# A change to a kernel

A Trainium2 kernel in raw Bass. Each change is traced through the code before it is run; then its result is given, and at the end why.

## The inputs

The reference program's inputs, by name, type and shape:

~~~text
L0_attn_a_x: float32 [1, 2048, 128]
L0_attn_a_Wq: float32 [128, 128]
L0_attn_a_Wk: float32 [128, 128]
L0_attn_a_Wv: float32 [128, 128]
L0_attn_b_Wq: float32 [128, 128]
L0_attn_b_bq: float32 [128]
L0_attn_b_Wk: float32 [128, 128]
L0_attn_b_bk: float32 [128]
L0_attn_b_Wv: float32 [128, 128]
L0_attn_b_bv: float32 [128]
L0_attn_b_Wp: float32 [128, 128]
L0_attn_b_bp: float32 [128]
L0_ffn_Wr: float32 [128, 8]
L0_ffn_br: float32 [8]
L0_ffn_W1: float32 [8, 128, 512]
L0_ffn_b1: float32 [8, 512]
L0_ffn_W2: float32 [8, 512, 128]
L0_ffn_b2: float32 [8, 128]
L1_attn_a_in_proj_w: float32 [512, 128]
L1_attn_a_conv_w: float32 [256, 1, 4]
L1_attn_a_conv_b: float32 [256]
L1_attn_a_x_proj_w: float32 [64, 256]
L1_attn_a_dt_proj_w: float32 [256, 64]
L1_attn_a_dt_proj_b: float32 [256]
L1_attn_a_A_log: float32 [256]
L1_attn_a_D: float32 [256]
L1_attn_a_out_proj_w: float32 [128, 256]
L1_attn_b_W_DQ: float32 [128, 32]
L1_attn_b_b_DQ: float32 [32]
L1_attn_b_W_UQ: float32 [32, 1024]
L1_attn_b_b_UQ: float32 [1024]
L1_attn_b_W_DKV: float32 [128, 32]
L1_attn_b_b_DKV: float32 [32]
L1_attn_b_W_UK: float32 [32, 1024]
L1_attn_b_b_UK: float32 [1024]
L1_attn_b_W_UV: float32 [32, 1024]
L1_attn_b_b_UV: float32 [1024]
L1_attn_b_W_QR: float32 [32, 256]
L1_attn_b_b_QR: float32 [256]
L1_attn_b_W_KR: float32 [128, 32]
L1_attn_b_b_KR: float32 [32]
L1_attn_b_W_O: float32 [1024, 128]
L1_attn_b_b_O: float32 [128]
L1_ffn_kernel: float32 [128, 128]
L1_ffn_bias: float32 [128]
L1_ffn_a: float32 [128, 16]
L1_ffn_b: float32 [16, 128]
L2_attn_a_W_in: float32 [128, 512]
L2_attn_a_conv_w: float32 [256, 1, 3]
L2_attn_a_conv_b: float32 [256]
L2_attn_a_W_B: float32 [256, 16]
L2_attn_a_W_C: float32 [256, 16]
L2_attn_a_A: float32 [16]
L2_attn_a_D: float32 [256]
L2_attn_a_W_out: float32 [256, 128]
L2_attn_b_wq: float32 [16, 128, 8]
L2_attn_b_bq: float32 [16, 1, 8]
L2_attn_b_wk: float32 [16, 128, 8]
L2_attn_b_bk: float32 [16, 1, 8]
L2_attn_b_wv: float32 [16, 128, 8]
L2_attn_b_bv: float32 [16, 1, 8]
L2_attn_b_wo: float32 [128, 128]
L2_attn_b_bo: float32 [128]
L2_ffn_wi: float32 [512, 128]
L2_ffn_bi: float32 [512]
L2_ffn_wo: float32 [128, 512]
L2_ffn_bo: float32 [128]
L2_ffn_lora_A: float32 [8, 16, 128]
L2_ffn_lora_B: float32 [8, 512, 16]
L2_ffn_gate_w: float32 [8, 128]
L2_ffn_gate_b: float32 [8]
L3_attn_a_Wq: float32 [128, 128]
L3_attn_a_Wk: float32 [128, 128]
L3_attn_a_Wv: float32 [128, 128]
L3_attn_a_Wkl: float32 [128, 128]
L3_attn_a_Wvl: float32 [128, 128]
L3_attn_a_haar_Wk: float32 [4, 8, 8]
L3_attn_a_haar_Wv: float32 [4, 8, 8]
L3_attn_a_haar_scale: float32 [4]
L3_attn_a_Wg: float32 [128, 256]
L3_attn_a_bg: float32 [128]
L3_attn_a_Wgo: float32 [1, 128]
L3_attn_a_bgo: float32 [1]
L3_attn_a_Wo: float32 [128, 128]
L3_attn_a_bo: float32 [128]
L3_attn_b_w_qkv: float32 [128, 384]
L3_attn_b_w_out: float32 [128, 128]
L3_attn_b_b_out: float32 [128]
L3_attn_b_mask_logits: float32 [5]
L3_ffn_gate_w: float32 [128, 8]
L3_ffn_gate_b: float32 [8]
L3_ffn_w1: float32 [8, 128, 512]
L3_ffn_b1: float32 [8, 512]
L3_ffn_w2: float32 [8, 512, 128]
L3_ffn_b2: float32 [8, 128]
~~~

## The kernel

This version passes the check below. Parts that the changes do not touch are left out, as marked.

~~~python
from contextlib import ExitStack
import numpy as np
import concourse.bass as bass
from concourse import mybir
F32 = mybir.dt.float32
BF16 = mybir.dt.bfloat16
ACT = mybir.ActivationFunctionType
ALU = mybir.AluOpType
AX = mybir.AxisListType
P = 128
T = 2048
D = 128
NT = T // P
CW = 512
NC = T // CW
# ... lines 16 to 20 left out
def tile(i):
    return slice(i * P, (i + 1) * P)
# ... lines 23 to 39 left out
    def sb(self, name, shape, dt=F32):
        return self.stack.enter_context(self.nc.sbuf_tensor(f"{self.name}_{name}", shape, dt))
    def ps(self, name, shape, dt=F32):
        return self.stack.enter_context(self.nc.psum_tensor(f"{self.name}_{name}", shape, dt))
# ... lines 44 to 49 left out
def residual_and_norm(g, pairs=None, bias=None, first=False, jobs=(), jobs_ready=None, tables_in=None, heads=None, router=None):
# ... lines 51 to 53 left out
    with Stage(g, "norm") as st:
# ... lines 55 to 67 left out
        turned, first_done, first_less, second_done, second_less, third_done, v_ready, v_done, ones_done = (st.sem(n) for n in (
            "turned", "first_done", "first_less", "second_done", "second_less", "third_done", "v_ready", "v_done", "ones_done"))
# ... lines 70 to 85 left out
        def evict_on_act(act, n):
            c, job, _who, _k = steps[n]
            act.wait_ge(summed, n + 1)
            act.activation(job.out[:, chunk(c)], ring[n % 4][0:job.out.shape[0], :], job.func or ACT.Identity,
# ... lines 90 to 101 left out
        def of(tiles, n):
            return tiles[n % 2][:, chunk(n // 2)]
        def part(a, n):
            return parts[n % 2][a][:, chunk(n // 2)]
        def first_part(act, n):
            if heads.turned is not None:
                act.wait_ge(turned, n + 1)
                act.activation(part(0, n), of(heads.rest, n), ACT.Identity).then_inc(first_done, 1)
            else:
                act.wait_ge(summed, n + 1)
                b = steps[n][1].bias
                act.activation(part(0, n), ring[n % 4][:], ACT.Identity, bias=0.0 if b is None else b).then_inc(first_done, 1)
        def less_first(dve, n):
            dve.wait_ge(first_done, n + 1)
            rest = of(heads.rest, n)
# ... lines 117 to 125 left out
        def second_part(act, n):
            act.wait_ge(on_dve if heads.turned is None else first_less, n + 1)
            act.activation(part(1, n), of(heads.rest, n), ACT.Identity).then_inc(second_done, 1)
        def less_second(dve, n):
            dve.wait_ge(second_done, n + 1)
            rest = of(heads.rest, n)
# ... lines 132 to 136 left out
        with nc.Block() as block:
            @block.tensor
            def _(pe):
# ... lines 140 to 200 left out
                for i in range(NT if heads is not None else 0):
                    ins = pe.matmul(v_banks[i // TPC][:, tile(i % TPC)], nT[:, tile(i)], heads.Wv, start=True, stop=True)
                    if i % TPC == TPC - 1:
                        ins.then_inc(v_ready, 1)
# ... lines 205 to 207 left out
            def _(dve):
# ... lines 209 to 249 left out
                if not last:
# ... lines 251 to 283 left out
                    for c in range(NC if heads is not None and heads.bv is not None else 0):
                        dve.wait_ge(v_ready, c + 1)
                        b = heads.bv.rearrange("p (h d) -> p h d", d=DH).unsqueeze(1).to_broadcast([P, TPC, HEADS, DH])
# ... lines 287 to 293 left out
            def _(pool):
                for c in range(NC if bias is not None else 0):
                    x = X[:, chunk(c)].rearrange("p (t d) -> p t d", d=D)
                    pool.tensor_tensor(x, x, bias.unsqueeze(1).to_broadcast([P, TPC, D]), ALU.add).then_inc(biased, 1)
# ... lines 298 to 301 left out
                def turn(n):
                    pool.wait_ge(on_dve, 2 * n + 2)
                    pool.tensor_tensor(of(heads.rest, n), of(heads.rest, n), of(heads.turned, n), ALU.add).then_inc(turned, 1)
                def third_part(n):
                    pool.wait_ge(second_less, n + 1)
                    pool.tensor_copy(part(2, n), of(heads.rest, n)).then_inc(third_done, 1)
# ... lines 308 to 324 left out
            def _(act):
# ... lines 326 to 329 left out
                def normalize(c):
# ... lines 331 to 333 left out
                    for k, i in enumerate(others(c)):
                        act.activation(centred[:, c % 2, tile(k)], X[:, tile(i)], ACT.Identity, bias=minus_mean[:, i:i + 1]).then_inc(centred_ready, 1)
# ... lines 336 to 338 left out
                    for k, i in enumerate(others(c)):
                        act.wait_ge(centred_ready, len(others(0)) * c + k + 1)
                        act.activation(xn[:, c % 2, tile(i % TPC)], centred[:, c % 2, tile(k)], ACT.Identity, scale=rstd[:, i:i + 1]).then_inc(act_xn_ready, 1)
                def turn_out(c):
                    act.wait_ge(fwd_ready, c + 1)
                    act.activation(nT[:, chunk(c)], fwd[c % 2][:], ACT.Identity).then_inc(nT_ready, 1)
                if not last:
# ... lines 346 to 363 left out
                    act.activation(nT[:, T - CW:T - HALF], tail[0][:, 0:HALF], ACT.Identity).then_inc(nT_ready, 1)
# ... lines 365 to 379 left out
                    for c in range(NC if heads is not None and heads.bv is None else 0):
                        act.wait_ge(v_ready, c + 1)
                        act.activation(heads.Vt[:, c * TPC:(c + 1) * TPC, :, 0:DH],
                                       v_banks[c][:].rearrange("p (t h d) -> p t h d", t=TPC, d=DH), ACT.Identity).then_inc(v_done, 1)
# ... lines 384 to 397 left out
def project(g, name, jobs, weights):
    nc = g.nc
    NB = 8
    with Stage(g, name) as st:
# ... lines 402 to 409 left out
        with nc.Block() as block:
# ... lines 411 to 423 left out
            def _(act):
                act.wait_ge(weights, 16)
                for n, (c, job, who, _k) in enumerate(steps):
                    if who == "act":
                        act.wait_ge(summed, n + 1)
                        M = job.out.shape[0]
                        act.activation(job.out[:, chunk(c)], banks[n % NB][0:M, :], job.func or ACT.Identity,
# ... lines 431 to 443 left out
def first_attention(g):
    nc, nT, yT, W = g.nc, g.nT, g.yT, g.W
    with Stage(g, "running_sum") as st:
# ... lines 447 to 449 left out
        v_ready, ones_ready, dve_done = st.sem("v_ready"), st.sem("ones_ready"), st.sem("dve_done")
        with nc.Block() as block:
            @block.tensor
            def _(pe):
                pe.wait_ge(g.loaded["L0a"], 16)
                for c in range(NC):
                    pe.matmul(banks[c][:], W["L0a_Wv"], nT[:, chunk(c)], start=True, stop=True).then_inc(v_ready, 1)
            @block.vector
            def _(dve):
                ch = Chain(dve, dve_done)
                ch.link(dve.memset(ones[:], 1.0))
                for c in range(NC):
                    dve.wait_ge(v_ready, c + 1)
# ... lines 463 to 470 left out
NF = FFN // P
# ... lines 472 to 477 left out
def route(g, mode):
    nc, W, v = g.nc, g.W, g.logits
    rows = {"gates": 24, "mask": 8, "pair": 19}[mode]
    with Stage(g, "route") as st:
# ... lines 482 to 490 left out
        def wide(m):
            return m[:].unsqueeze(2).to_broadcast([P, NT, E_N])
        with nc.Block() as block:
# ... lines 494 to 508 left out
            def _(act):
# ... lines 510 to 514 left out
                for c in range(NC if need_f else 0):
                    act.wait_ge(turned_ready, c + 1)
                    act.activation(g.gateT_f[:, chunk(c)], turned_f[c % 2][:], ACT.Identity).then_inc(f_copied, 1)
# ... lines 518 to 561 left out
def experts(g, weights, name, b2, selector):
# ... lines 563 to 565 left out
    STEPS = NC * NF
    TURN = 2 * STEPS
    SLOTS, LAG = 4, 2
    with Stage(g, "experts") as st:
# ... lines 570 to 578 left out
        with nc.Block() as block:
            @block.sync
            def _(sp):
                for p in range(2):
                    sp.dma_start(wbuf[p][:], dram[p * P:(p + 1) * P, :]).then_inc(w_in[p], 16)
                with sp.Fori(1, E_N // 2) as k:
                    for p in range(2):
                        sp.wait_ge(w2_done, k * TURN - TURN + STEPS * (p + 1))
                        sp.dma_start(wbuf[p][:], dram[bass.ds(k * (2 * P) + p * P, P), :]).then_inc(w_in[p], 16)
            @block.tensor
            def _(pe):
                pe.wait_ge(weights, 16)
                for c in range(NC):
                    pe.matmul(acc[c][:], b2, g.gateT_f[:, chunk(c)], start=True, stop=False, skip_group_check=True)
                with pe.Fori(0, E_N // 2) as k:
                    for n in range(TURN + LAG):
                        if n < TURN:
                            p, c, f = n // STEPS, n // NF % NC, n % NF
# ... lines 597 to 608 left out
                        if n >= LAG:
                            m = n - LAG
                            p, c, f = m // STEPS, m // NF % NC, m % NF
                            pe.wait_ge(hg_ready, k * TURN + (m + 1))
                            pe.matmul(acc[c][:], wbuf[p][:, FFN + f * D:FFN + (f + 1) * D], hg[m % SLOTS][:],
                                      start=False, stop=False, skip_group_check=True).then_inc(w2_done, 1)
                for c in range(NC):
                    pe.matmul(acc[c][:], g.zeros_bf[0:1, 0:P], g.zeros_bf[0:1, :], start=False, stop=True,
                              skip_group_check=True).then_inc(acc_ready, 1)
            @block.scalar
            def _(act):
                with act.Fori(0, E_N // 2) as k:
                    for n in range(TURN):
                        p, f = n // STEPS, n % NF
# ... lines 623 to 625 left out
                        if n % STEPS == 0:
# ... lines 627 to 630 left out
                for c in range(0, NC, 2):
                    act.wait_ge(acc_ready, c + 1)
                    act.activation(yT[:, chunk(c)], acc[c][:], ACT.Identity).then_inc(y_done, 1)
# ... lines 634 to 655 left out
HEADS, DH = 16, 8
# ... lines 657 to 697 left out
class HeadRows:
# ... lines 699 to 711 left out
    def fill_keys(self, eng):
        for k in self.ks:
            eng.dma_start(k[self.fill_at:self.fill_at + 3, :].rearrange("p (n k) -> p n k", k=FILL),
                          self.fill.unsqueeze(1).to_broadcast([3, T // FILL, FILL])).then_inc(self.filled, 16)
# ... lines 716 to 729 left out
def load_queries(g, eng, h, a, q_rows, arrived, halves=(0, 1)):
    part = g.scratch["q_parts"][a:a + 1, h * DH:(h + 1) * DH, :]
    n, at = 3 - a, (0, 3, 5)[a] * DH
    for low in (HIGH * x for x in halves):
        eng.dma_start(q_rows[low + at:low + at + n * DH, :], part.to_broadcast([n, DH, T])).then_inc(arrived, 16)
# ... lines 735 to 738 left out
def load_small(g, sp, h, q_rows, k_rows, arrived):
    q_dram, k_dram = g.scratch["q_parts"], g.scratch["k_parts"]
    rows = slice(h * DH, (h + 1) * DH)
    sp.dma_start(q_rows[SIX:HIGH, :], q_dram[4:5, rows, :].to_broadcast([2, DH, T])).then_inc(arrived, 16)
# ... lines 743 to 748 left out
def head_loop(g, Vt, attnT, rows, causal):
    nc = g.nc
    groups, S = exp_steps(causal)
# ... lines 752 to 770 left out
    with Stage(g, "heads") as st:
        sps = [st.ps(f"sps{i}", [P, CW]) for i in range(SB)]
        mps = [st.ps(f"mps{i}", [P, 2 * CW]) for i in range(2)]
# ... lines 774 to 807 left out
        with nc.Block() as block:
# ... lines 809 to 868 left out
            def _(pe):
                def max_pass(xs):
                    for x in xs:
# ... lines 872 to 877 left out
                        for b in range(0, w, CW):
                            n = min(CW, w - b)
                            low = HIGH if b and h else 0
                            ins = pe.matmul(mps[x % 2][:, b:b + n], qs[h % SETS][low:low + SIX, tile(i)],
# ... lines 882 to 885 left out
                    for x in xs:
                        _i, _half, w, diag = units[x % U]
                        if diag:
                            pe.matmul(mps[x % 2][:, w - P:w], g.ident_bf[:], g.mask_q[:], start=False, stop=True).then_inc(mx_ready, 1)
# ... lines 890 to 908 left out
                def product(h, s):
# ... lines 910 to 917 left out
                    for n, j, c, off, place in groups[s]:
                        row = 32 * (c if place < NC else place - NC)
                        p = pslot[(h * S + n) % PS][:, 0:CW - off]
                        if causal and (s == 0 or place >= NC):
                            at = (SECOND.index(j) * HEADS + h) * (SECOND_AT + ROW) + (SECOND_AT if s == 0 else 0)
                            ins = pe.matmul(ops[row:row + SECOND_AT + ROW, off:CW], v_flat[:, at:at + SECOND_AT + ROW], p, start=(s == 0),
                                            stop=True, tile_position=(0, row), skip_group_check=True)
                        else:
                            ins = pe.matmul(ops[row:row + ROW, off:CW], Vt[:, j, h, :], p, start=(s == 0), stop=(causal or s == NG - 1),
                                            tile_position=(0, row), skip_group_check=causal)
# ... lines 928 to 956 left out
                for a in range(A):
                    at = (a % 4) * (CW // 2)
                    pe.matmul(mps[a // 4][:, at:at + CW // 2], spread[:, a, :], z[:], start=True, stop=True).then_inc(spread_done, 1)
            @block.scalar
            def _(act):
                def copy_max(h):
# ... lines 963 to 966 left out
                    act.activation(mT[h % 2][:], sps[e % SB][:, 0:P // 2].bitcast(BF16)[0:3 * NT, :], ACT.Identity).then_inc(ex_done, 1)
                def copy_out(h):
# ... lines 969 to 971 left out
                    act.activation(osb[h % 2][:], ops[:], ACT.Identity).then_inc(o_copied, 1)
                for n, t in enumerate(rows.twice):
                    act.activation(t[:], rows.q[n + 1][:], ACT.Identity, scale=2.0).then_inc(doubled, 1)
# ... lines 975 to 996 left out
            def _(dve):
# ... lines 998 to 1008 left out
                for x in range(HEADS * U):
# ... lines 1010 to 1016 left out
                    dve.tensor_reduce(mx[h % 2][:, i, half:half + 1], mps[x % 2][:, 0:w], AX.X, ALU.max).then_inc(mx_taken, 1)
# ... lines 1018 to 1029 left out
                for c in range(NC):
                    dve.wait_ge(spread_done, 2 * c + 2)
                    dve.tensor_tensor(attnT[:, chunk(c)], attnT[:, chunk(c)], mps[c // 2][:, (c % 2) * CW:(c % 2 + 1) * CW],
# ... lines 1033 to 1085 left out
                    ps = product.ps("ps", [P, 2, P])
# ... lines 1087 to 1149 left out
def causal_inputs(g, xi, acc, u, e):
    nc, W, ready = g.nc, g.W, g.loaded["L1a"]
    K = 4
    with Stage(g, "causal_in") as st:
        both = st.sb("both", [P, 2, DI])
# ... lines 1155 to 1164 left out
        with nc.Block() as block:
# ... lines 1166 to 1185 left out
            def _(act):
                def tap(c):
                    for i in range(2):
                        act.activation(acc[i][:, chunk(c)], xi[i][:, c * CW:(c + 1) * CW], ACT.Identity,
# ... lines 1190 to 1195 left out
                def copy_sizes(c):
                    for i in range(2):
# ... lines 1198 to 1200 left out
                        act.activation(acc[i][:, chunk(c)], dt_ps[n % len(dt_ps)][:], ACT.Identity,
# ... lines 1202 to 1206 left out
                act.activation(both[:], both_ps[:], ACT.Identity).then_inc(both_copied, 1)
# ... lines 1208 to 1269 left out
def clipped_scan(g, e, u_both, states):
    nc = g.nc
    with Stage(g, "clipped") as st:
# ... lines 1273 to 1283 left out
        with nc.Block() as block:
            @block.scalar
            def _(act):
                for i in range(2):
                    act.activation(ep[:, i], e[:, i].rearrange("p b t -> p t b"), ACT.Identity).then_inc(e_there, 1)
                    act.activation(up[:, i], u_both[:, i, :].rearrange("p (b t) -> p t b", t=BLK), ACT.Identity).then_inc(u_there, 1)
                act.wait_ge(bound_done, 1)
                for i in range(2):
                    for kind, out in enumerate((low, high)):
                        act.activation(out[:, i], bound[:, kind, i].rearrange("p t b -> p b t"), ACT.Identity).then_inc(bound_there, 1)
            @block.vector
            def _(dve):
# ... lines 1296 to 1311 left out
                for t in range(BLK):
                    shape = [P, 2, 2, NBLK]
                    if t:
                        ch.link(dve.tensor_tensor(bound[:, :, :, t], bound[:, :, :, t - 1], ep[:, :, t].unsqueeze(1).to_broadcast(shape), ALU.mult))
                    ch.link(dve.tensor_tensor(bound[:, :, :, t], bound[:, :, :, t], up[:, :, t].unsqueeze(1).to_broadcast(shape), ALU.add))
# ... lines 1317 to 1320 left out
                while d < NBLK:
                    n = NBLK - d
                    old, new = factor[level % 2], factor[1 - level % 2]
                    ch.link(dve.tensor_tensor(tmp[:, :, :, 0:n], maps[:, :, :, 0:n], old[:, :, d:].unsqueeze(1).to_broadcast([P, 3, 2, n]), ALU.mult))
                    ch.link(dve.tensor_tensor(tmp[:, :, :, 0:n], tmp[:, :, :, 0:n], maps[:, 0:1, :, d:].to_broadcast([P, 3, 2, n]), ALU.add))
                    ch.link(dve.tensor_tensor(tmp[:, 1:3, :, 0:n], tmp[:, 1:3, :, 0:n], maps[:, 1:2, :, d:].to_broadcast([P, 2, 2, n]), ALU.max))
                    ch.link(dve.tensor_tensor(tmp[:, 1:3, :, 0:n], tmp[:, 1:3, :, 0:n], maps[:, 2:3, :, d:].to_broadcast([P, 2, 2, n]), ALU.min))
# ... lines 1328 to 1334 left out
                for i in range(2):
                    s = states[i][:].rearrange("p (b t) -> p b t", t=BLK)
                    ch.link(dve.tensor_tensor(e[:, i], e[:, i], start[:, i, 0:NBLK].unsqueeze(2).to_broadcast([P, NBLK, BLK]), ALU.mult))
# ... lines 1338 to 1376 left out
N_STATE = 16
def state_layer(g):
    nc, W, ready = g.nc, g.W, g.loaded["L2a"]
    K = 3
    with Stage(g, "ssm_mem") as mem:
# ... lines 1382 to 1385 left out
        state, product = mem.sb("state", [N_STATE, T]), mem.sb("product", [N_STATE, T])
        residual_and_norm(g, *g.pending, jobs=[Job(xi[i][:, 1:1 + T], [(W["L2a_in"][:, i * P:(i + 1) * P], g.nT)]) for i in range(2)]
                + [Job(z[i], [(W["L2a_in"][:, DI + i * P:DI + (i + 1) * P], g.nT)], None, ACT.Silu) for i in range(2)], jobs_ready=ready)
        with Stage(g, "scan") as st:
# ... lines 1390 to 1393 left out
            with nc.Block() as block:
                @block.scalar
                def _(act):
                    def tap(c):
                        for i in range(2):
                            act.activation(acc[i][:, chunk(c)], xi[i][:, c * CW:(c + 1) * CW], ACT.Identity,
# ... lines 1400 to 1437 left out
                def _(dve):
# ... lines 1439 to 1448 left out
                    def scan(c):
# ... lines 1450 to 1452 left out
                        dve.tensor_tensor_scan(state[:, chunk(c)], g.decay[:, 0:1].to_broadcast([N_STATE, CW]), bps[c % 2][0:N_STATE, :],
                                               0.0 if c == 0 else state[:, c * CW - 1:c * CW], ALU.mult, ALU.add).then_inc(state_done, 1)
                        dve.wait_ge(state_done, c + 1)
                        dve.wait_ge(c_ready, c + 1)
                        dve.tensor_tensor(product[:, chunk(c)], state[:, chunk(c)], cps[c % 2][0:N_STATE, :], ALU.mult).then_inc(product_done, 1)
# ... lines 1458 to 1478 left out
def lora_experts(g):
# ... lines 1480 to 1482 left out
    with Stage(g, "lora") as st:
# ... lines 1484 to 1490 left out
        (a_ready, a_copied, e_ready, am_ready, v_ready, v_copied, first_in, first_out, both_in, both_out, hs_ready, hs_used,
         o_ready, y_ready) = (st.sem(n) for n in (
             "a_ready", "a_copied", "e_ready", "am_ready", "v_ready", "v_copied", "first_in", "first_out", "both_in", "both_out",
             "hs_ready", "hs_used", "o_ready", "y_ready"))
        with nc.Block() as block:
            @block.tensor
            def _(pe):
                def enter(c):
# ... lines 1499 to 1503 left out
                    pe.matmul(vps[:], g.pair_sum[:], g.gateT[:, chunk(c)], start=True, stop=True).then_inc(v_ready, 1)
# ... lines 1505 to 1521 left out
                def change(u):
# ... lines 1523 to 1526 left out
                    pe.matmul(hps[u % BANKS][:], W["L2f_B"][:, f * P:(f + 1) * P], am[1][:, chunk(c)], start=False, stop=True,
                              skip_group_check=True).then_inc(both_in, 1)
# ... lines 1529 to 1555 left out
            def _(act):
                def leave(c):
                    act.wait_ge(a_ready, c + 1)
                    act.activation(aT[:, chunk(c)], aps[:], ACT.Identity).then_inc(a_copied, 1)
                    act.wait_ge(v_ready, c + 1)
                    act.activation(val[:, chunk(c)], vps[:], ACT.Identity).then_inc(v_copied, 1)
# ... lines 1562 to 1606 left out
def latent_attention(g):
    nc, W, ready, nT = g.nc, g.W, g.loaded["L1b"], g.nT
    with Stage(g, "mla_mem") as mem:
# ... lines 1610 to 1615 left out
        with Stage(g, "mla_loop_mem") as lm:
# ... lines 1617 to 1621 left out
            with Stage(g, "mla_prep") as st:
# ... lines 1623 to 1626 left out
                v_ready, g_ready, b_ready, done = (st.sem(n) for n in ("v_ready", "g_ready", "b_ready", "done"))
                A, size = W["L2a_A"], st.sb("size", [N_STATE, 1])
                sized, on_act, soft = st.sem("sized"), st.sem("on_act"), st.sem("soft")
                with nc.Block() as block:
                    @block.tensor
                    def _(pe):
                        for i in range(NT):
                            ins = pe.matmul(vps[:, i, :], nT[:, tile(i)], W["L1b_Wk"][:, 0:DC], start=True, stop=True)
                        ins.then_inc(v_ready, 1)
# ... lines 1636 to 1643 left out
                        for h in range(MLA_H):
                            ins = pe.matmul(yps[:], W["L1b_bUV"][:, h:h + 1].to_broadcast([P, P]), wo[:, h, :], start=(h == 0), stop=(h == MLA_H - 1))
# ... lines 1646 to 1652 left out
                    def _(dve):
# ... lines 1654 to 1658 left out
                        dve.wait_ge(v_ready, 1)
                        dve.tensor_tensor(Vt[:, :, 0:DC], vps[:], W["L1b_bkv"].unsqueeze(1).to_broadcast([P, NT, DC]), ALU.add)
# ... lines 1661 to 1681 left out
def latent_head_loop(g, cq, keys, mrow, minus, Vt, L, pc):
    nc = g.nc
    S = NT * 2
# ... lines 1685 to 1690 left out
    with Stage(g, "latent_heads") as st:
# ... lines 1692 to 1745 left out
        with nc.Block() as block:
# ... lines 1747 to 1858 left out
            def _(act):
                def take_query(h, c):
                    act.wait_ge(q_ready, NC * h + c + 1)
                    act.activation(qc[h % 2][:, chunk(c)], query_bank(h, c)[:], ACT.Identity).then_inc(q_copied, 1)
                def copy_max(h):
# ... lines 1864 to 1866 left out
                    act.activation(mT[h % 2][:], tps, ACT.Identity).then_inc(m_copied, 1)
# ... lines 1868 to 1950 left out
WINDOW = 64
SLOT = 256
WIDE = P + WINDOW
LEVELS = 4
def load_nine(g, sp, h, q_rows, k_rows, arrived):
    q_dram, k_dram = g.scratch["q_parts"], g.scratch["k_parts"]
    rows = slice(h * DH, (h + 1) * DH)
    for a in range(3):
        at = slice(3 * DH * a, 3 * DH * (a + 1))
        sp.dma_start(q_rows[at, :], q_dram[a:a + 1, rows, :].to_broadcast([3, DH, T])).then_inc(arrived, 16)
# ... lines 1961 to 1964 left out
def local_head_loop(g, Vt, attnT, rows_of):
    nc = g.nc
    G = NC
# ... lines 1968 to 1971 left out
    with Stage(g, "local_heads") as st:
        sps = [st.ps(f"sps{i}", [P, TPC, SLOT]) for i in range(2)]
        mps = st.ps("mps", [P, TPC, SLOT])
# ... lines 1975 to 1993 left out
        with nc.Block() as block:
# ... lines 1995 to 2036 left out
            def _(pe):
                def max_group(n):
# ... lines 2039 to 2044 left out
                    for c in (0, 2):
                        pe.matmul(mps[:, c:c + 2, 0:WIDE], g.ident_bf[:], masks["query_first" if n % G == c == 0 else "query"][:],
                                  start=True, stop=False)
                    for c in range(TPC):
                        i = TPC * x + c
                        own = slice(WINDOW if i == 0 else 0, WIDE)
                        ins = pe.matmul(mps[:, c, own], q[0:PAIRS * DH, tile(i)], k[0:PAIRS * DH, max(P * i - WINDOW, 0):P * (i + 1)],
# ... lines 2052 to 2113 left out
            def _(act):
                def copy_max(h):
# ... lines 2116 to 2118 left out
                    act.activation(mT[h % 2][:], turn_place(h), ACT.Identity).then_inc(m_copied, 1)
                def copy_out(h):
# ... lines 2121 to 2123 left out
                    act.activation(osb[h % 2][:], ops[h % 2][:], ACT.Identity).then_inc(o_copied, 1)
# ... lines 2125 to 2139 left out
            def _(dve):
                for o in ops:
                    dve.memset(o[:], 0.0).then_inc(dve_cleared, 1)
                for n in range(N):
# ... lines 2144 to 2147 left out
                    dve.tensor_reduce(m[h % 2][:, TPC * x:TPC * (x + 1)], mps[:, :, 0:WIDE], AX.X, ALU.max).then_inc(mx_taken, 1)
# ... lines 2149 to 2156 left out
def phi_halves(act, e, r, x, low_ready, exp_ready, n):
    act.activation(e, x, ACT.Relu, scale=-1.0).then_inc(low_ready, 1)
    act.activation(r, x, ACT.Relu)
    act.wait_ge(low_ready, n + 1)
    act.activation(e, e, ACT.Exp, scale=-1.0).then_inc(exp_ready, 1)
def phi(dve, out, e, r, exp_ready, rounded, done, n):
    dve.wait_ge(exp_ready, n + 1)
    dve.tensor_scalar(e, e, -1.0, None, ALU.add).then_inc(rounded, 1)
    dve.wait_ge(rounded, n + 1)
    dve.scalar_tensor_tensor(out, e, 1.0, r, ALU.add, ALU.add).then_inc(done, 1)
CALLS = LEVELS + 1
STEPS = CALLS * NT
PAIRS_AT_ONCE = NT // 2
VH = DH * HEADS
RING = 5
def global_inputs(g, qp, qtok, ntok, Wc, w):
    nc, nT, W = g.nc, g.nT, g.W
    with Stage(g, "global_in") as st:
# ... lines 2175 to 2179 left out
        (summed, turned, low_ready, exp_ready, rounded, q_done, n_copied, made, w_copied, q_turned, qtok_copied, share, share_exp) = (
            st.sem(n) for n in ("summed", "turned", "low_ready", "exp_ready", "rounded", "q_done", "n_copied", "made", "w_copied",
                                "q_turned", "qtok_copied", "share", "share_exp"))
        with nc.Block() as block:
            @block.tensor
            def _(pe):
# ... lines 2186 to 2191 left out
                    ins.then_inc(turned, 1)
                for level in range(LEVELS):
                    if level % 2 == 0:
                        pe.wait_ge(n_copied, level // 2 + 1)
                    for x, (base, haar) in enumerate((("L3a_WkO", 2 * level), ("L3a_WvO", 2 * level + 1))):
                        at = 2 * (level % 2) + x
                        ins = pe.matmul(nps[level // 2][:, tile(at)], W[base], W["L3a_haar"][:, tile(haar)], start=True, stop=True)
                    ins.then_inc(made, 1)
                for c in range(NC):
                    pe.wait_ge(q_done, c + 1)
                    for i in range(TPC):
                        ins = pe.transpose(qps[c][:, tile(i)], qp[:, tile(TPC * c + i)], g.ident[:])
                    ins.then_inc(q_turned, 1)
            @block.scalar
            def _(act):
                for c in range(NC):
                    act.wait_ge(summed, c + 1)
                    if c >= 2:
                        act.wait_ge(q_done, c - 1)
                    phi_halves(act, e[c % 2][:], r[c % 2][:], qps[c][:], low_ready, exp_ready, c)
                act.wait_ge(share, 2)
                act.activation(w[:], w[:], ACT.Exp).then_inc(share_exp, 1)
                for c in range(NC):
                    act.wait_ge(q_turned, c + 1)
                    act.activation(qtok[:, chunk(c)], qps[c][:], ACT.Identity).then_inc(qtok_copied, 1)
            @block.vector
            def _(dve):
                ch = Chain(dve, share)
                dve.wait_ge(g.loaded["L3a"], 16)
                dve.tensor_copy(Wc[:, 0, :], W["L3a_kv0"])
                ch.link(dve.tensor_reduce(s1[:], W["L3a_scale"], AX.X, ALU.max))
                ch.link(dve.tensor_scalar(w[:], W["L3a_scale"], s1[:, 0:1], None, ALU.subtract))
                for c in range(NC):
                    phi(dve, qp[:, chunk(c)], e[c % 2][:], r[c % 2][:], exp_ready, rounded, q_done, c)
                    dve.wait_ge(turned, c + 1)
                    dve.tensor_copy(ntok[:, chunk(c)], nps[c][:]).then_inc(n_copied, 1)
                dve.wait_ge(share_exp, 1)
                ch.link(dve.tensor_reduce(s1[:], w[:], AX.X, ALU.add))
                ch.link(dve.reciprocal(s1[:], s1[:]))
                ch.link(dve.tensor_scalar(w[:], w[:], s1[:, 0:1], None, ALU.mult))
                for level in range(LEVELS):
                    at = 2 * (level % 2)
                    dve.wait_ge(made, 2 * (level // 2) + 2)
                    dve.tensor_copy(Wc[:, level + 1, 0:P], nps[level // 2][:, tile(at)])
                    dve.tensor_scalar(Wc[:, level + 1, P:2 * P], nps[level // 2][:, tile(at + 1)], w[:, level:level + 1], None,
                                      ALU.mult).then_inc(w_copied, 1)
def linear_levels(g, qp, qtok, ntok, Wc, tri, means, own_head, fixed_in, glob):
    nc, nT = g.nc, g.nT
    with Stage(g, "linear") as st:
        tps = [st.ps(f"tps{i}", [P, 2 * CW]) for i in range(2)]
        kps = st.ps("kps", [P, CW])
# ... lines 2243 to 2249 stand in the diff
        e = [st.sb(f"e{i}", [P, 2, P]) for i in range(2)]
# ... lines 2251 to 2265 stand in the diff
        def carried(n):
            return (NT - 1) * (n // NT) + n % NT
        def of(ring, n):
            return ring[(n // 2) % RING][:, n % 2, :]
        with nc.Block() as block:
            @block.tensor
            def _(pe):
                def mean_group(G):
                    level, c = divmod(G, NC)
                    if G > NC:
                        pe.wait_ge(mean_copied, G - NC)
                    for i in range(TPC):
                        ins = pe.matmul(mps[:, tile(i)], ntok[:, tile(TPC * c + i)], means[:, level - 1, :], start=True, stop=True)
                    ins.then_inc(mean_ready, 1)
                def keys_values(p):
                    level, G = p // PAIRS_AT_ONCE, p // 2
                    if p:
                        pe.wait_ge(low_ready, p)
                        pe.wait_ge(r_ready, p)
                        pe.wait_ge(v_ready, p)
                    if level:
                        pe.wait_ge(mean_copied, G - NC + 1)
                    for j in range(2):
                        n = 2 * p + j
                        x = mean[G % 2][:, tile(n % TPC)] if level else nT[:, tile(n)]
                        ins = pe.matmul(kvps[:, j, :], x, Wc[:, level, :], start=True, stop=True)
                    ins.then_inc(kv_ready, 1)
                def prefix(n):
                    pe.wait_ge(prod_ready, n + 1)
                    if n >= 2:
                        pe.wait_ge(q_done, n - 1)
                    for x in range(2):
                        ins = pe.matmul(tps[n % 2][:, chunk(x)], tri, prod[n % 3][:, chunk(x)], start=True, stop=True)
# ... lines 2299 to 2319 stand in the diff
                prefix(0)
                for n in range(STEPS):
                    if n + 1 < STEPS:
                        prefix(n + 1)
                    key_prefix(n)
                    if n >= 2 and (n - 2) % NT:
                        earlier_tiles(n - 2)
                    if n % 2 == 0 and n + LEAD < STEPS:
                        keys_values((n + LEAD) // 2)
                    if n % TPC == 1 and NT <= n + LEAD + 1 < STEPS:
                        mean_group((n + LEAD + 1) // TPC)
                    if n % NT < NT - 1:
                        add_to_state(n)
                for n in (STEPS - 2, STEPS - 1):
                    earlier_tiles(n)
            @block.scalar
            def _(act):
                def key_halves(p):
                    act.wait_ge(kv_ready, p + 1)
                    if p >= 2:
                        act.wait_ge(k_ready, p - 1)
                    x = kvps[:, :, 0:P]
                    act.activation(e[p % 2][:], x, ACT.Relu, scale=-1.0).then_inc(low_ready, 1)
                    act.activation(r[p % 2][:], x, ACT.Relu).then_inc(r_ready, 1)
                    if p >= RING:
                        act.wait_ge(den_ready, 2 * (p - RING) + 2)
                        act.wait_ge(state_summed, carried(2 * (p - RING) + 1) + (0 if (2 * (p - RING) + 1) % NT == NT - 1 else 1))
                    act.activation(v1[p % RING][:, :, 0:VH], kvps[:, :, P:2 * P], ACT.Identity).then_inc(v_ready, 1)
                    act.wait_ge(low_ready, p + 1)
                    act.activation(e[p % 2][:], e[p % 2][:], ACT.Exp, scale=-1.0).then_inc(exp_ready, 1)
                    act.wait_ge(exp_ready, p + 1)
# ... lines 2351 to 2356 stand in the diff
                    if n >= 4:
                        act.wait_ge(reduced, n - 3)
                    act.activation(terms[n % 4][:, :, DH], ips[:], ACT.Identity).then_inc(inter_copied, 1)
                def copy_mean(G):
                    act.wait_ge(mean_ready, G - NC + 1)
                    if G >= NC + 2:
                        act.wait_ge(kv_ready, 2 * (G - 2) + 2)
                    act.activation(mean[G % 2][:], mps[:], ACT.Identity).then_inc(mean_copied, 1)
                act.wait_ge(ones_set, RING)
# ... lines 2366 to 2371 stand in the diff
                        key_halves((n + LEAD) // 2)
                    if n % TPC == 1 and NT <= n + LEAD + 1 < STEPS:
                        copy_mean((n + LEAD + 1) // TPC)
                for n in (STEPS - 2, STEPS - 1):
                    copy_earlier(n)
            @block.vector
            def _(dve):
                def queries(n):
                    return qtok[:, tile(n % NT)].rearrange("p (h d) -> p h d", d=DH)
                def times_queries(n):
                    dve.wait_ge(tri_ready, n + 1)
                    if n >= 4:
                        dve.wait_ge(reduced, n - 3)
# ... lines 2385 to 2402 stand in the diff
                    dve.wait_ge(den_taken, n + 1)
                    if n % NT:
                        dve.wait_ge(inter_copied, carried(n))
                    if n % TPC == 0 and G >= 2:
                        dve.wait_ge(scaled, G - 1)
                    depth = DH + 1 if n % NT else DH
                    dve.tensor_reduce(sums[G % 2][:, n % TPC, :], terms[n % 4][:, :, 0:depth], AX.X, ALU.add).then_inc(reduced, 1)
                def invert(G):
                    dve.wait_ge(reduced, TPC * (G + 1))
                    if G >= 2:
                        dve.wait_ge(scaled, G - 1)
                    den = sums[G % 2][:, :, VH:]
                    dve.scalar_tensor_tensor(rec[G % 2][:], den, 1e-6, den, ALU.max, ALU.max).then_inc(den_done, 1)
                    dve.wait_ge(den_done, G + 1)
                    dve.reciprocal(rec[G % 2][:], rec[G % 2][:]).then_inc(rec_ready, 1)
                dve.wait_ge(fixed_in, 16)
                for n in range(STEPS + 3):
                    if n < STEPS:
                        times_queries(n)
                        if n and (n - 1) % NT < NT - 1:
                            own_heads(n - 1)
                    if n >= 3:
# ... lines 2425 to 2432 stand in the diff
                    pool.wait_ge(rounded, 2 * p + 2)
                    pool.wait_ge(r_ready, p + 1)
                    if p >= RING:
                        pool.wait_ge(den_ready, 2 * (p - RING) + 2)
                        pool.wait_ge(state_summed, carried(2 * (p - RING) + 1) + (0 if (2 * (p - RING) + 1) % NT == NT - 1 else 1))
                    pool.tensor_tensor(ktok[p % RING][:], e[p % 2][:], r[p % 2][:], ALU.add).then_inc(k_ready, 1)
                def products(n):
                    pool.wait_ge(k_ready, n // 2 + 1)
                    pool.wait_ge(v_ready, n // 2 + 1)
                    if n >= 3:
                        pool.wait_ge(tri_ready, n - 2)
                    pool.tensor_tensor(prod[n % 3][:].rearrange("p (e h d) -> p e h d", h=HEADS, d=DH),
                                       of(ktok, n).rearrange("p (h d) -> p h d", d=DH).unsqueeze(1).to_broadcast([P, DH, HEADS, DH]),
                                       of(v1, n)[:, 0:VH].rearrange("p (e h) -> p e h", h=HEADS).unsqueeze(3).to_broadcast([P, DH, HEADS, DH]),
                                       ALU.mult).then_inc(prod_ready, 1)
                def divide(G):
                    pool.wait_ge(rec_ready, G + 1)
                    out = glob[:, chunk(G)] if G < NC else part[G % 2][:].rearrange("p c x -> p (c x)")
                    pool.tensor_tensor(out.rearrange("p (c h e) -> p c h e", h=HEADS, e=DH),
                                       sums[G % 2][:, :, 0:VH].rearrange("p c (e h) -> p c h e", h=HEADS),
                                       rec[G % 2][:].unsqueeze(3).to_broadcast([P, TPC, HEADS, DH]), ALU.mult).then_inc(scaled, 1)
                def add_level(G):
# ... lines 2455 to 2471 stand in the diff
                for p in range(2):
                    keys(p)
                for n in range(STEPS):
# ... lines 2475 to 2489 stand in the diff
def global_channels(g, glob_tok, local, glob, diff):
    nc = g.nc
    with Stage(g, "global_out") as st:
        back = [st.ps(f"back{c}", [P, CW]) for c in range(NC)]
        turned, copied, taken = st.sem("turned"), st.sem("copied"), st.sem("taken")
        with nc.Block() as block:
            @block.tensor
            def _(pe):
                for c in range(NC):
                    for i in range(TPC):
                        ins = pe.transpose(back[c][:, tile(i)], glob_tok[:, tile(TPC * c + i)], g.ident[:])
                    ins.then_inc(turned, 1)
            @block.scalar
            def _(act):
                for c in range(NC):
                    act.wait_ge(turned, c + 1)
                    act.activation(glob[:, chunk(c)], back[c][:], ACT.Identity).then_inc(copied, 1)
            @block.vector
            def _(dve):
                for c in range(NC):
                    dve.wait_ge(copied, c + 1)
                    dve.tensor_tensor(diff[:, chunk(c)], local[:, chunk(c)], back[c][:], ALU.subtract).then_inc(taken, 1)
def hale_attention(g):
    nc, nT, W, ready = g.nc, g.nT, g.W, g.loaded["L3a"]
    with Stage(g, "hale_mem") as mem:
        local = mem.sb("local", [P, T])
        with Stage(g, "hale_masks") as masks:
            Vt = masks.sb("Vt", [P, NT, HEADS, ROW])
            g.local = {n: masks.sb(n, [P, 2, WIDE], BF16) for n in ("key", "key_first", "query", "query_first")}
            rows = HeadRows(masks, LOCAL_SETS, PAIRS * DH, g.minus[32:35, :], False)
            with Stage(g, "hale_qk") as st:
                qT, kT = st.sb("qT", [P, T]), st.sb("kT", [P, T])
                f = st.sb("masks_f32", [P, len(g.local), 2, WIDE])
                mask_in = st.sem("mask_in")
                with nc.Block() as block:
                    @block.sync
                    def _(sp):
                        sp.dma_start(f[:].rearrange("p n t k -> p (n t k)"), g.big["local_masks"]).then_inc(mask_in, 16)
                masks_done = st.sem("masks_done")
                def round_masks(pool):
                    pool.wait_ge(mask_in, 16)
                    for n, t in enumerate(g.local.values()):
                        pool.tensor_copy(t[:], f[:, n]).then_inc(masks_done, 1)
                residual_and_norm(g, *g.pending, jobs_ready=ready, heads=Heads(rows, (qT, kT), [
                    Job(qT, [(W["L3a_Wq"], nT)]), Job(kT, [(W["L3a_Wkl"], nT)])], Vt, W["L3a_Wvl"], task=round_masks))
            local_head_loop(g, Vt, local, rows)
        with Stage(g, "hale_global") as st:
            fixed = st.sb("fixed", [P, (1 + LEVELS) * P + HEADS])
            tri, own_head = fixed[:, 0:P], fixed[:, (1 + LEVELS) * P:]
            means = fixed[:, P:(1 + LEVELS) * P].rearrange("p (l t) -> p l t", t=P)
            qp, qtok, ntok, glob_tok, kl = (st.sb(n, [P, T]) for n in ("qp", "qtok", "ntok", "glob_tok", "kl"))
# ... lines 2541 to 2547 left out
            global_inputs(g, qp, qtok, ntok, Wc, w)
            linear_levels(g, qp, qtok, ntok, Wc, tri, means, own_head, fixed_in, glob_tok)
            glob, hidden, alpha = ntok, qp, qtok
# ... lines 2551 to 2678 left out
def local_masks():
    p, t = np.arange(P)[:, None], np.arange(P)[None, :]
    own = (p <= t) & (p > t - WINDOW)
    w = np.arange(WINDOW)[None, :]
    before = p > w + (P - WINDOW)
# ... lines 2684 to 2686 left out
    key, key_first = np.concatenate([own, before], axis=1), np.concatenate([own, np.zeros((P, WINDOW), bool)], axis=1)
# ... lines 2688 to 2759 left out
        def sb(name, shape, dt=F32):
            return ctx.enter_context(nc.sbuf_tensor(name, shape, dt))
# ... lines 2762 to 2876 left out
~~~

## The check

Each version is built for the chip and then run in the instruction-level simulator with its race detector on. The run must end, and the outputs must be finite and agree with the reference within bounds. A version can fail by a data race, a semaphore race, a deadlock, NaN or inf, wrong values, a read of memory that it has not written, or a refusal by the build. The simulator fills memory that was never written with NaN and refuses most reads of bytes that still belong to an earlier tile.

## Change 1, to the kernel above

~~~diff
--- before.py
+++ after.py
@@ -2243,7 +2243,7 @@
         ips = st.ps("ips", [P, VH + HEADS])
         mps = st.ps("mps", [P, CW])
         kvps = st.ps("kvps", [P, 2, 2 * P])
-        den_ps, state_ps = kps[:, 0:P], kps[:, P:P + VH + HEADS]
+        den_ps, state_ps = [kps[:, tile(i)] for i in range(2)], kps[:, 2 * P:2 * P + VH + HEADS]
         prod = [st.sb(f"prod{i}", [P, DH * P]) for i in range(3)]
         ktok = [st.sb(f"ktok{i}", [P, 2, P]) for i in range(RING)]
         v1 = [st.sb(f"v1_{i}", [P, 2, VH + HEADS]) for i in range(RING)]
@@ -2251,15 +2251,15 @@
         r = [st.sb(f"r{i}", [P, 2, P]) for i in range(2)]
         mean = [st.sb(f"mean{i}", [P, CW]) for i in range(2)]
         terms = [st.sb(f"terms{i}", [P, VH + HEADS, DH + 1]) for i in range(4)]
-        own = [st.sb(f"own{i}", [P, VH + HEADS]) for i in range(2)]
-        state = [st.sb(f"state{i}", [P, VH + HEADS]) for i in range(2)]
+        den = [st.sb(f"den{i}", [P, P]) for i in range(4)]
+        state = [st.sb(f"state{i}", [P, VH + HEADS]) for i in range(4)]
         sums = [st.sb(f"sums{i}", [P, TPC, VH + HEADS]) for i in range(2)]
         rec = [st.sb(f"rec{i}", [P, TPC, HEADS]) for i in range(2)]
         part = [st.sb(f"part{i}", [P, TPC, P]) for i in range(2)]
         (ones_set, mean_ready, mean_copied, kv_ready, low_ready, r_ready, v_ready, exp_ready, rounded, k_ready, prod_ready, tri_ready,
-         den_ready, q_done, den_taken, state_summed, own_ready, state_ready, inter_ready, inter_copied, reduced, den_done, rec_ready, scaled, added) = (
+         den_ready, q_done, den_copied, den_taken, state_summed, state_ready, inter_ready, inter_copied, reduced, den_done, rec_ready, scaled, added) = (
              st.sem(n) for n in ("ones_set", "mean_ready", "mean_copied", "kv_ready", "low_ready", "r_ready", "v_ready", "exp_ready",
-                                 "rounded", "k_ready", "prod_ready", "tri_ready", "den_ready", "q_done", "den_taken", "state_summed", "own_ready", "state_ready", "inter_ready",
+                                 "rounded", "k_ready", "prod_ready", "tri_ready", "den_ready", "q_done", "den_copied", "den_taken", "state_summed", "state_ready", "inter_ready",
                                  "inter_copied", "reduced", "den_done", "rec_ready", "scaled", "added"))
         NG, NPAIR = STEPS // TPC, STEPS // 2
         LEAD = 6
@@ -2299,21 +2299,20 @@
                     ins.then_inc(tri_ready, 1)
                 def key_prefix(n):
                     pe.wait_ge(k_ready, n // 2 + 1)
-                    if carried(n):
-                        pe.wait_ge(own_ready, carried(n))
-                    if n:
-                        pe.wait_ge(den_taken, n)
-                    pe.matmul(den_ps, tri, of(ktok, n), start=True, stop=True).then_inc(den_ready, 1)
+                    if n >= 2:
+                        pe.wait_ge(den_copied, n - 1)
+                    pe.matmul(den_ps[n % 2], tri, of(ktok, n), start=True, stop=True).then_inc(den_ready, 1)
                 def earlier_tiles(n):
                     m = carried(n) - 1
                     pe.wait_ge(state_ready, m + 1)
                     if m:
                         pe.wait_ge(inter_copied, m)
-                    pe.matmul(ips[:], qp[:, tile(n % NT)], state[m % 2][:], start=True, stop=True).then_inc(inter_ready, 1)
+                    pe.matmul(ips[:], qp[:, tile(n % NT)], state[m % 4][:], start=True, stop=True).then_inc(inter_ready, 1)
                 def add_to_state(n):
                     m = carried(n)
-                    pe.wait_ge(den_taken, n + 1)
-                    pe.matmul(state_ps, of(ktok, n), of(v1, n), start=True, stop=True).then_inc(state_summed, 1)
+                    if m:
+                        pe.wait_ge(state_ready, m)
+                    pe.matmul(state_ps, of(ktok, n), of(v1, n), start=(n % NT == 0), stop=True, skip_group_check=True).then_inc(state_summed, 1)
                 for p in range(LEAD // 2):
                     keys_values(p)
                 pe.wait_ge(fixed_in, 16)
@@ -2351,6 +2350,11 @@
                     act.activation(e[p % 2][:], e[p % 2][:], ACT.Identity, bias=g.W["minus_one"]).then_inc(rounded, 1)
                     act.wait_ge(rounded, 2 * p + 1)
                     act.activation(e[p % 2][:], e[p % 2][:], ACT.Identity, bias=g.W["plus_one"]).then_inc(rounded, 1)
+                def copy_den(n):
+                    act.wait_ge(den_ready, n + 1)
+                    if n >= 4:
+                        act.wait_ge(den_taken, n - 3)
+                    act.activation(den[n % 4][:], den_ps[n % 2], ACT.Identity).then_inc(den_copied, 1)
                 def copy_earlier(n):
                     m = carried(n) - 1
                     act.wait_ge(inter_ready, m + 1)
@@ -2366,6 +2370,7 @@
                 for p in range(LEAD // 2):
                     key_halves(p)
                 for n in range(STEPS):
+                    copy_den(n)
                     if n >= 2 and (n - 2) % NT:
                         copy_earlier(n - 2)
                     if n % 2 == 0 and n + LEAD < STEPS:
@@ -2385,18 +2390,14 @@
                     dve.tensor_tensor(terms[n % 4][:, 0:VH, 0:DH].rearrange("p (e h) d -> p e h d", h=HEADS),
                                       tps[n % 2][:].rearrange("p (e h d) -> p e h d", h=HEADS, d=DH),
                                       queries(n).unsqueeze(1).to_broadcast([P, DH, HEADS, DH]), ALU.mult).then_inc(q_done, 1)
-                def keys_times_queries(n):
-                    dve.wait_ge(den_ready, n + 1)
-                    dve.tensor_tensor(terms[n % 4][:, VH:, 0:DH], den_ps.rearrange("p (h d) -> p h d", d=DH), queries(n),
-                                      ALU.mult).then_inc(den_taken, 1)
                 def own_heads(n):
                     m = carried(n)
                     dve.wait_ge(state_summed, m + 1)
-                    if m >= 2:
-                        dve.wait_ge(state_ready, m - 1)
-                    dve.tensor_tensor(own[m % 2][:].rearrange("p (e h) -> p e h", h=HEADS),
+                    if m >= 4:
+                        dve.wait_ge(inter_ready, m - 3)
+                    dve.tensor_tensor(state[m % 4][:].rearrange("p (e h) -> p e h", h=HEADS),
                                       state_ps.rearrange("p (e h) -> p e h", h=HEADS),
-                                      own_head.unsqueeze(1).to_broadcast([P, DH + 1, HEADS]), ALU.mult).then_inc(own_ready, 1)
+                                      own_head.unsqueeze(1).to_broadcast([P, DH + 1, HEADS]), ALU.mult).then_inc(state_ready, 1)
                 def sum_terms(n):
                     G = n // TPC
                     dve.wait_ge(q_done, n + 1)
@@ -2425,8 +2426,6 @@
                         sum_terms(n - 3)
                         if (n - 2) % TPC == 0:
                             invert((n - 2) // TPC - 1)
-                    if n < STEPS:
-                        keys_times_queries(n)
             @block.gpsimd
             def _(pool):
                 def keys(p):
@@ -2455,17 +2454,12 @@
                     pool.wait_ge(scaled, G + 1)
                     at = chunk(G % NC)
                     pool.tensor_tensor(glob[:, at], glob[:, at], part[G % 2][:].rearrange("p c x -> p (c x)"), ALU.add).then_inc(added, 1)
-                def hand_on(n):
-                    m = carried(n)
-                    pool.wait_ge(own_ready, m + 1)
-                    if m >= 2:
-                        pool.wait_ge(inter_ready, m - 1)
-                    if m:
-                        pool.wait_ge(state_ready, m)
-                    if n % NT == 0:
-                        pool.tensor_copy(state[m % 2][:], own[m % 2][:]).then_inc(state_ready, 1)
-                    else:
-                        pool.tensor_tensor(state[m % 2][:], state[(m - 1) % 2][:], own[m % 2][:], ALU.add).then_inc(state_ready, 1)
+                def keys_times_queries(n):
+                    pool.wait_ge(den_copied, n + 1)
+                    if n >= 4:
+                        pool.wait_ge(reduced, n - 3)
+                    pool.tensor_tensor(terms[n % 4][:, VH:, 0:DH], den[n % 4][:].rearrange("p (h d) -> p h d", d=DH),
+                                       qtok[:, tile(n % NT)].rearrange("p (h d) -> p h d", d=DH), ALU.mult).then_inc(den_taken, 1)
                 for t in v1:
                     pool.memset(t[:, :, VH:], 1.0).then_inc(ones_set, 1)
                 pool.wait_ge(ones_set, RING)
@@ -2475,15 +2469,15 @@
                     products(n)
                     if n % 2 and n + 3 < STEPS:
                         keys((n + 3) // 2)
-                    if n >= 3 and (n - 3) % NT < NT - 1:
-                        hand_on(n - 3)
+                    if n >= 2:
+                        keys_times_queries(n - 2)
                     G = n // TPC - 2
                     if n % TPC == 2 and G >= 0:
                         divide(G)
                     if n % TPC == 3 and G >= NC:
                         add_level(G)
-                for n in (STEPS - 3, STEPS - 2):
-                    hand_on(n)
+                for n in (STEPS - 2, STEPS - 1):
+                    keys_times_queries(n)
                 for G in (NG - 2, NG - 1):
                     divide(G)
                     add_level(G)
~~~

### Trace

1. The diff, in order:
   - Views: `den_ps` becomes two 128-column views of `kps`, and `state_ps` moves to columns 256–399.
   - SBUF: `own` (2 tiles) goes, `den` (4 tiles) arrives, and `state` grows from 2 to 4.
   - Semaphores: `own_ready` goes and `den_copied` arrives.
   - PE `key_prefix`: alternates views; the `own_ready` and `den_taken` waits become `den_copied >= n - 1`.
   - PE `earlier_tiles`: reads `state[m % 4]`.
   - PE `add_to_state`: drops the `den_taken` wait, waits on `state_ready`, and starts only at `n % NT == 0`.
   - ACT: new `copy_den`, called first in each trip.
   - DVE: `keys_times_queries` leaves; `own_heads` writes `state[m % 4]` and increments `state_ready`.
   - Pool: `hand_on` goes; `keys_times_queries` arrives, reading `den`.

2. Space and shapes. `own` freed 2 × 576 = 1152 bytes per partition, two more `state` tiles take 1152, and `den` takes 4 × 512 = 2048. Growth is 2048 bytes, small. In PSUM, `kps` is [128, 512] fp32, one bank of 2 KiB; 256 + 144 = 400 columns fit. `tps` takes 4 banks, and `kps`, `ips`, `mps`, `kvps` one each: 8 in all. So `den_ps[0]`, `den_ps[1]` and `state_ps` all lie in one bank, over all four quadrants.

3. Operand legality. Pool now reads `den[n % 4]` and `qtok`, both SBUF, and writes `terms`, SBUF. The PSUM operand `den_ps` is read by ACT only. Each `den` tile is written by `copy_den(n)` before `pool.wait_ge(den_copied, n + 1)` passes. No illegal or unwritten operand here.

4. The `den` ring. `copy_den(4)` overwrites `den[0]` after `den_taken >= 1`, when Pool has read tile 0. A middle trip, n=40, waits for `den_taken >= 37`, tile 36 consumed, and 36 % 4 = 40 % 4. Last, n=79 waits for 76, tile 75. The same bytes of `den_ps` are also ordered: `key_prefix(2)` waits for `den_copied >= 1`, so tile 0 has left view 0.

5. The `terms` ring. Pool writes the den columns of `terms[n % 4]` after `reduced >= n - 3`, so `sum_terms(n-4)` has finished. `sum_terms` still waits for `den_taken >= n + 1`. Pool covers tiles 0–77 in the loop and 78, 79 after it: 80 increments. That ring closes.

6. The `state` ring. `own_heads` with m=4 waits for `inter_ready >= 1`, meaning the matmul that read `state[0]` has finished. At the level edge n=16, `carried(16)` = 15, and `earlier_tiles(17)` uses m = 16 - 1 = 15; it reads `state[3]`, written by `own_heads(16)`. `state_ready` has one producer, DVE, so its counts are in order. The ring closes.

7. Can it deadlock? PE trip n: `prefix(n+1)`, `key_prefix(n)`, `earlier_tiles(n-2)`, perhaps `keys_values` or `mean_group`, `add_to_state(n)`. `key_prefix(n)` needs ACT's `copy_den(n-2)`, from an earlier trip. `add_to_state(n)` needs `own_heads(n-1)`, which DVE runs after `times_queries(n)`; that needs `tri_ready >= n + 1`, from PE's trip n-1. `earlier_tiles(n-2)` needs state index `carried(n-2) - 1`, handled in DVE trip n-2. `copy_den(n)` needs Pool's tile n-4, called in Pool trip n-2, whose `products(n-2)` needs `tri_ready` from older trips. At the end DVE runs to n=82, so tile 79 is summed and `invert(19)` runs. No cycle appears.

8. The removed waits on the shared bank. Before, `add_to_state(n)` waited for `den_taken >= n + 1`, although its columns are disjoint from `den_ps`; and `key_prefix(n)` waited for `own_ready`, so DVE had finished with `state_ps`. Those waits kept PE off the bank during every read. Does anything replace them?

9. First trips. At n=0 PE issues `key_prefix(0)` into columns 0–127, which releases `copy_den(0)` on ACT through `den_ready >= 1`. PE goes on with `keys_values(3)`, waiting for `low_ready`, `r_ready` and `v_ready` of 3. Those come from `key_halves(2)`, which ACT finishes before `copy_den(0)`; they do not cover the copy. Then `add_to_state(0)` has m=0 and no wait of its own. It writes columns 256–399 of the bank while ACT may be reading columns 0–127. No wait on `den_copied` stands between them.
   - At n=1 there is no `den_copied` wait either, so `key_prefix(1)` can write the bank while ACT reads view 0, and while DVE's `own_heads(0)` reads `state_ps`. `add_to_state(1)` waits for `state_ready >= 1`, which concerns DVE only, not `copy_den(1)`.

10. A middle trip, n=40. `key_prefix(40)` waits for `den_copied >= 39`, so copies 0–38 are done; copy 39 may still be reading view 1 of the bank. `own_heads(39)` may be reading `state_ps`, since PE has no `state_ready` wait for it before `key_prefix(40)`. ACT `copy_den(n)` and DVE `own_heads(n)` are also mutually unordered, a read against a read. The PSUM page of the Trainium skill says any two of these engines in one bank × quadrant collide, disjoint columns and reads against reads included. The accesses recur in every trip and nothing orders them: a bank conflict.

11. The accumulation. `add_to_state(n)` uses `start=False` for n % 16 != 0 and expects to add to columns 256–399. But `key_prefix(n)`, issued just before it, is a `start=True` matmul in the same bank over all 128 partitions. The Trainium skill's PSUM page states that `first_mm` clears the written bits of the whole bank in those quadrants, not only of the columns written. `add_to_state(1)` then finds its bits clear and overwrites: `state_ps` holds tile 1 alone instead of tiles 0 + 1. `skip_group_check=True` does not change that. With the removed `hand_on` no other running sum exists, so every carried state after the first of a level is wrong and finite.

12. Weighing. Rings, counts, space and operands close. Two faults stand. The unordered accesses of PE, ACT and DVE to the `kps` bank occur from tile 0 on and would be reported during the run. The lost accumulation is certain on any schedule, but shows as wrong values only when outputs are compared. With a race detector on that counts bank conflicts, the conflict is forecast to be met first; wrong values are the alternative if disjoint columns of a bank pass it.

Verdict before the run: it fails with a data race (chance of passing: 3 in 100).

### Result

The version failed with a data race.

~~~text
PsumBankConflict: PSUM bank conflict (core 0): Activation READ(45_linear_kps) and the earlier PE WRITE(45_linear_kps) both use PSUM bank 4, partitions 0-31, and nothing orders them: the earlier instruction is PE instruction #10854 and engine Activation is only synchronized with PE instructions through #10848.
Prior Instruction I-33973 :  PE Matmult wait:S[45_linear_k_ready]>=1 out=[dt.float32@45_linear_kps_set+128:[[512, 128], [1, 128]]] in=[dt.float32@45_linear_ktok0_set+128:[[256, 128], [1, 128]], dt.float32@43_hale_global_fixed_set:[[656, 128], [1, 128]]] start_tensor_calc=True stop_tensor_calc=True tile_size=(128, 128) tile_position=(0, 0)  update:S[45_linear_den_ready]++1
Current Instruction I-35214 : ACT Activation wait:S[45_linear_den_ready]>=1 out=[dt.float32@45_linear_den0_set:[[128, 128], [1, 128]]] in=[dt.float32@45_linear_kps_set:[[512, 128], [1, 128]], 0, 1, 0] func=ActivationFunctionType.Identity  update:S[45_linear_den_copied]++1
Prior Instruction Traceback:
  File
~~~

## Trying a fix

Step 9 holds: I-33973 is `key_prefix(1)` (`kps` offset 128), unordered with I-35214, `copy_den(0)` (`den_ready` 1); the traceback is cut. Repair must order every PE write against reads and, per step 11, isolate `state_ps`. Swapping it with `ips` leaves the den bank only PE and ACT.

~~~diff
--- before.py
+++ after.py
@@ -2241,8 +2241,8 @@
         tps = [st.ps(f"tps{i}", [P, 2 * CW]) for i in range(2)]
         kps = st.ps("kps", [P, CW])
-        ips = st.ps("ips", [P, VH + HEADS])
+        state_ps = st.ps("state_ps", [P, VH + HEADS])[:]
         mps = st.ps("mps", [P, CW])
         kvps = st.ps("kvps", [P, 2, 2 * P])
-        den_ps, state_ps = [kps[:, tile(i)] for i in range(2)], kps[:, 2 * P:2 * P + VH + HEADS]
+        den_ps, ips = [kps[:, tile(i)] for i in range(2)], kps[:, 2 * P:2 * P + VH + HEADS]
         prod = [st.sb(f"prod{i}", [P, DH * P]) for i in range(3)]
         ktok = [st.sb(f"ktok{i}", [P, 2, P]) for i in range(RING)]
@@ -2300,6 +2300,8 @@
                 def key_prefix(n):
                     pe.wait_ge(k_ready, n // 2 + 1)
-                    if n >= 2:
-                        pe.wait_ge(den_copied, n - 1)
+                    if n:
+                        pe.wait_ge(den_copied, n)
+                    if n >= 4:
+                        pe.wait_ge(inter_copied, carried(n - 3))
                     pe.matmul(den_ps[n % 2], tri, of(ktok, n), start=True, stop=True).then_inc(den_ready, 1)
                 def earlier_tiles(n):
@@ -2308,5 +2310,6 @@
                     if m:
                         pe.wait_ge(inter_copied, m)
-                    pe.matmul(ips[:], qp[:, tile(n % NT)], state[m % 4][:], start=True, stop=True).then_inc(inter_ready, 1)
+                    pe.wait_ge(den_copied, min(n + 3, STEPS))
+                    pe.matmul(ips, qp[:, tile(n % NT)], state[m % 4][:], start=True, stop=True).then_inc(inter_ready, 1)
                 def add_to_state(n):
                     m = carried(n)
@@ -2361,5 +2364,5 @@
                     if n >= 4:
                         act.wait_ge(reduced, n - 3)
-                    act.activation(terms[n % 4][:, :, DH], ips[:], ACT.Identity).then_inc(inter_copied, 1)
+                    act.activation(terms[n % 4][:, :, DH], ips, ACT.Identity).then_inc(inter_copied, 1)
                 def copy_mean(G):
                     act.wait_ge(mean_ready, G - NC + 1)
~~~

In the den bank, `key_prefix(n)` follows copies n-1 and `copy_earlier(n-3)`; `earlier_tiles(n-2)` follows `copy_den(n)`. The sum's bank has only PE and DVE, ordered by `state_summed` and `state_ready`, and no foreign `start=True` clears its bits. Eight banks still suffice. The main new risk is deadlock, but every added wait names an ACT copy whose PE matmul was issued earlier; counts hold at level edges (`carried(16)` = 15) and at 80. Chance of passing: 88 in 100.

The patched version passed the check.

The pass confirms that the conflict is gone and the outputs agree; the patched version was not run on a chip. The patch cures the fault: waits now order every write to the den bank against ACT's reads, and the running sum has its own bank. No run tested these two parts separately. It gives up overlap: `key_prefix(n)` waits for copy n-1, so the two den views no longer let it run beside that copy.

## Why change 1 failed

The Trainium skill's PSUM page counts collisions by bank and 32-partition quadrant, so disjoint columns do not help. Before the change, `den_taken` ended DVE's read of `den_ps` before PE's next write to the bank, and `own_ready` did so for `state_ps`. The page says the chip does not arbitrate: overlapping accesses raise an error and colliding reads mostly return wrong data, so a run there would go wrong whenever the two overlap.

The trace in hindsight. The forecast was right, and step 9 decided it. The `add_to_state(0)` write that it names first is not the one in the message.

Step 7 is false at a level edge: "`add_to_state(n)` needs `own_heads(n-1)`" fails at n=16, where `carried(16)` = 15 needs index 14, that is `own_heads(14)`; the absence of a cycle still holds.

The second fault, step 11's lost accumulation, was not shown by any run, since the first one stopped at the conflict. The patched version lacks it: `state_ps` no longer shares a bank with `key_prefix`. The result settles step 12's doubt about disjoint columns: the checker counts them.

To carry over. When waits are removed because PSUM views no longer overlap, list every access by bank and quadrant, and from the first trip on find an order, direct or through other waits, for each pair on different engines that shares both. Also check whether a `start=True` matmul in the same bank and quadrant falls inside another view's running sum.
